# Reordering the attention prologue: projection, weight-splitting and PSUM bank schedule across all engines

A Trainium2 kernel in raw Bass, reviewed for correctness before it was run.

## The reference

~~~python
import numpy as np
import jax
import jax.numpy as jnp
def _softmax(x, axis=-1):
    return jax.nn.softmax(x, axis=axis)
def _gelu(x):
    return jax.nn.gelu(x, approximate=True)
def _silu(x):
    return jax.nn.silu(x)
def _sigmoid(x):
    return jax.nn.sigmoid(x)
def _layernorm(x, axis=-1, eps=1e-05):
    m = jnp.mean(x, axis=axis, keepdims=True)
    v = jnp.var(x, axis=axis, keepdims=True)
    return (x - m) / jnp.sqrt(v + eps)
def _scatter_add(tgt, idx, src, axis=0):
    return tgt.at[idx].add(src)
def _segment_sum(src, seg, n):
    return jax.ops.segment_sum(src, seg, n)
kernel_name = 'mk_xattn_ffn_d1_seqx_r4_265f0b'
def setup_inputs(seed: int=0):
    np.random.seed(seed)
    _w = jnp.asarray
    def _rec_inputs():
        import jax
        import jax.numpy as jnp
        _rk = jax.random.key(seed)
        x = 7.22e-05 + 1 * jax.random.normal(jax.random.fold_in(_rk, 1), (8, 112, 512), jnp.float32)
        _lenS = 112 - jax.random.randint(jax.random.fold_in(_rk, 7), (8,), 0, max(1, 112 // 4) + 1, jnp.int32)
        _lenS2 = 375 - jax.random.randint(jax.random.fold_in(_rk, 8), (8,), 0, max(1, 375 // 4) + 1, jnp.int32)
        _ctx_512P = jax.random.normal(jax.random.fold_in(_rk, 11), (8, 16, 128), jnp.float32)
        _ctx_512c = jax.random.dirichlet(jax.random.fold_in(_rk, 511), 0.3 * jnp.ones((16,), jnp.float32), (8, 375))
        _ctx_512t = jnp.einsum('bsk,bkd->bsd', _ctx_512c, _ctx_512P)
        _ctx_512t = _ctx_512t * jax.lax.rsqrt(jnp.mean(jnp.square(_ctx_512t)) + 1e-12) * 0.953939
        ctx_512 = -0.000514642 + 1.00011 * (_ctx_512t + 0.3 * jax.random.normal(jax.random.fold_in(_rk, 611), (8, 375, 128), jnp.float32))
        return (x, ctx_512)
    x, ctx_512 = _rec_inputs()
    def _L0_xattn_setup():
        import jax, jax.numpy as jnp
        import numpy as np
        B, S, H, NH, L = (2, 512, 512, 16, 128)
        HD = H // NH
        key = jax.random.key(seed)
        k1, k2, k3, k4, k5 = jax.random.split(key, 5)
        scale = 0.02
        return {'q': jax.random.normal(k1, (B, S, H), dtype=jnp.float32), 'latent_kv': jax.random.normal(k2, (B, S, L), dtype=jnp.float32), 'Wq': jax.random.normal(k3, (H, H), dtype=jnp.float32) * scale, 'Wkv_expand': jax.random.normal(k4, (2 * H, L), dtype=jnp.float32) * scale, 'Wout': jax.random.normal(k5, (H, H), dtype=jnp.float32) * scale}
    _L0_xattn_all = _L0_xattn_setup()
    _L0_xattn_in = {k: v for k, v in _L0_xattn_all.items() if k in ('Wq', 'Wkv_expand', 'Wout')}
    del _L0_xattn_all
    def _L0_ffn_setup():
        import jax, jax.numpy as jnp
        import numpy as np
        TOP_K = 2
        key = jax.random.key(seed)
        ks = jax.random.split(key, 6)
        B, S, H, F, E = (1, 512, 512, 352, 8)
        Fs = 2 * F
        std = jnp.float32(0.02)
        return {'hidden_states': jax.random.normal(ks[0], (B, S, H), jnp.float32), 'gate_weight': jax.random.normal(ks[1], (E, H), jnp.float32) * std, 'gate_up_weights': jax.random.normal(ks[2], (E, 2 * F, H), jnp.float32) * std, 'down_weights': jax.random.normal(ks[3], (E, H, F), jnp.float32) * std, 'shared_gate_up': jax.random.normal(ks[4], (2 * Fs, H), jnp.float32) * std, 'shared_down': jax.random.normal(ks[5], (H, Fs), jnp.float32) * std}
    _L0_ffn_all = _L0_ffn_setup()
    _L0_ffn_in = {k: v for k, v in _L0_ffn_all.items() if k in ('gate_weight', 'gate_up_weights', 'down_weights', 'shared_gate_up', 'shared_down')}
    del _L0_ffn_all
    return {'x': x, 'ctx_512': ctx_512, 'L0_xattn_Wq': _L0_xattn_in['Wq'], 'L0_xattn_Wkv_expand': _L0_xattn_in['Wkv_expand'], 'L0_xattn_Wout': _L0_xattn_in['Wout'], 'L0_ffn_gate_weight': _L0_ffn_in['gate_weight'], 'L0_ffn_gate_up_weights': _L0_ffn_in['gate_up_weights'], 'L0_ffn_down_weights': _L0_ffn_in['down_weights'], 'L0_ffn_shared_gate_up': _L0_ffn_in['shared_gate_up'], 'L0_ffn_shared_down': _L0_ffn_in['shared_down']}
def reference(x, ctx_512, L0_xattn_Wq, L0_xattn_Wkv_expand, L0_xattn_Wout, L0_ffn_gate_weight, L0_ffn_gate_up_weights, L0_ffn_down_weights, L0_ffn_shared_gate_up, L0_ffn_shared_down):
    import jax
    import jax.numpy as jnp
    def _L0_xattn_ref(q, latent_kv, Wq, Wkv_expand, Wout):
        import jax, jax.numpy as jnp
        import numpy as np
        B, S, H, NH, L = (2, 512, 512, 16, 128)
        HD = H // NH
        b, sq, _ = q.shape
        sk = latent_kv.shape[1]
        qp = q @ Wq.T
        kv = latent_kv @ Wkv_expand.T
        k, v = jnp.split(kv, 2, axis=-1)
        qh = qp.reshape(b, sq, NH, HD).transpose(0, 2, 1, 3)
        kh = k.reshape(b, sk, NH, HD).transpose(0, 2, 1, 3)
        vh = v.reshape(b, sk, NH, HD).transpose(0, 2, 1, 3)
        inv_sqrt_d = 1.0 / jnp.sqrt(jnp.float32(HD))
        scores = jnp.einsum('bhqd,bhkd->bhqk', qh, kh) * inv_sqrt_d
        causal = jnp.tril(jnp.ones((sq, sk), dtype=bool))
        scores = jnp.where(causal, scores, jnp.finfo(scores.dtype).min)
        attn = jax.nn.softmax(scores, axis=-1)
        out = jnp.einsum('bhqk,bhkd->bhqd', attn, vh)
        out = out.transpose(0, 2, 1, 3).reshape(b, sq, H)
        return out @ Wout.T
    def _L0_ffn_ref(hidden_states, gate_weight, gate_up_weights, down_weights, shared_gate_up, shared_down):
        import jax, jax.numpy as jnp
        import numpy as np
        TOP_K = 2
        B, S, H = hidden_states.shape
        E, twoF, _ = gate_up_weights.shape
        F = twoF // 2
        T = B * S
        x = hidden_states.reshape(T, H)
        logits = x @ gate_weight.T
        scores = jax.nn.softmax(logits, axis=-1)
        topk_w, topk_idx = jax.lax.top_k(scores, TOP_K)
        combine = jnp.zeros((T, E), x.dtype).at[jnp.arange(T)[:, None], topk_idx].add(topk_w)
        gu = jnp.einsum('th,efh->tef', x, gate_up_weights)
        act = jax.nn.silu(gu[..., :F]) * gu[..., F:]
        y = jnp.einsum('tef,te,ehf->th', act, combine, down_weights)
        Fs = shared_gate_up.shape[0] // 2
        sgu = x @ shared_gate_up.T
        sact = jax.nn.silu(sgu[:, :Fs]) * sgu[:, Fs:]
        y = y + sact @ shared_down.T
        return y.reshape(B, S, H)
    x = x + _L0_xattn_ref(_layernorm(x, axis=-1), ctx_512, L0_xattn_Wq, L0_xattn_Wkv_expand, L0_xattn_Wout)
    x = x + _L0_ffn_ref(_layernorm(x, axis=-1), L0_ffn_gate_weight, L0_ffn_gate_up_weights, L0_ffn_down_weights, L0_ffn_shared_gate_up, L0_ffn_shared_down)
    return x
_drawn_inputs = setup_inputs
def setup_inputs(seed=0):
    import zlib
    import numpy as np
    out = dict(_drawn_inputs(seed))
    spreads = {}
    factors = {'L0_xattn_Wq': 8.0,
     'L0_ffn_gate_weight': 5.505,
     'L0_ffn_gate_up_weights': 4.622,
     'L0_ffn_down_weights': 4.645,
     'L0_ffn_shared_gate_up': 3.661,
     'L0_ffn_shared_down': 3.662}
    for name, (base, spread) in spreads.items():
        noise = np.random.default_rng([zlib.crc32(name.encode()), seed]).standard_normal(out[name].shape)
        drawn = base * np.exp(spread * noise) if base else spread * noise
        out[name] = jnp.asarray(drawn.astype(out[name].dtype))
    for name, factor in factors.items():
        out[name] = (out[name] * factor).astype(out[name].dtype)
    return out
~~~

## The kernel before

This version passed the check below.

Parts that the change does not touch are left out, as marked.

~~~python
import numpy as np
import concourse.bass as bass
from concourse import mybir
from concourse.alu_op_type import AluOpType as ALU
ACT = mybir.ActivationFunctionType
F32 = mybir.dt.float32
U32 = mybir.dt.uint32
I32 = mybir.dt.int32
F32R = mybir.dt.float32r
AX = mybir.AxisListType
P = 128
LN_EPS = 1e-5
MASKED = -3.0e38
class SbufMap:
    def __init__(self, nc):
        self.nc = nc
        self.at = -(-nc.sbuf_base // 32) * 32
    def region(self, nbytes):
        start, self.at = self.at, self.at + -(-nbytes // 32) * 32
        assert self.at <= self.nc.sbuf_usable_end, self.at
        return start
    def tensor(self, name, shape, dtype=F32):
# ... lines 23 to 29 left out
def build(nc, x, ctxT, wqT, wkvT, woT, gateT, guT, dnT, sguT, sdnT, out):
    NB, SQ, H = x.shape
    L = ctxT.shape[0]
    C = H // P
    HD = 32
    NH = H // HD
    R = P // HD
    E = guT.shape[0]
    F = dnT.shape[1]
    FS = sdnT.shape[0]
    T = NB * SQ
    TOPK = 2
    NT = (TOPK * T + E * (P - 1)) // P
    BLK = 4
    NBLK = NB // BLK
    W = BLK * SQ
    NX = T // P
    XB = (BLK, NX - BLK)
    X0 = (0, BLK)
    XC = tuple(slice(X0[t] * P, (X0[t] + XB[t]) * P) for t in range(NBLK))
    WX = tuple(n * P for n in XB)
    RING = 2 * P
    assert NX * P == T and NX == 7
    FK = [(k, min(P, F - k)) for k in range(0, F, P)]
    FSK = [(k, min(P, FS - k)) for k in range(0, FS, P)]
    NJ = len(FSK)
    ND = NJ - 1
    assert all(w == P for _, w in FSK[:ND]) and FSK[ND][1] == P // 2
    SCALE = float(np.float32(1.0) / np.sqrt(np.float32(HD)))
    assert L == P and NT == 21 and NB == 8 and R == 4
    m = SbufMap(nc)
    GU, DN = C * 2 * F, len(FK) * H
# ... lines 62 to 89 left out
    SD_BUF = (0, 1, 2, 0, 2, 1)
# ... lines 91 to 107 left out
    RP = 2
# ... lines 109 to 119 left out
    XW = H + 8
# ... lines 121 to 176 left out
    bank = [nc.alloc_psum_tensor(f"bank{i}", [P, 512], F32) for i in range(8)]
    S = bank[0:4]
    A, B, CC, D = bank[4:8]
    xs_dram = nc.dram_tensor("xs_dram", [NT * P, XW], F32, kind="Internal")
# ... lines 181 to 197 left out
    s = {n: nc.alloc_semaphore(f"s_{n}") for n in names}
    with nc.Block() as block:
        @block.sync
        def _(sp):
# ... lines 202 to 209 left out
            sp.dma_start(xres[:, 1, :], x_rows[P:2 * P, :]).then_inc(s["xt1"], 16)
            sp.dma_start(xres[:, 2:BLK, :], tiles_of(x_rows, 2, BLK)).then_inc(s["xt2"], 16)
            for c in range(C):
                sp.dma_start(w_q[:, c, :], wqT[c * P:(c + 1) * P, :]).then_inc(s[f"wq{c}"], 16)
# ... lines 214 to 244 left out
            def next_sg(j):
                sp.wait_ge(s["sg"], NBLK * (j - 1))
                load_sg(j)
            def next_sd(j):
# ... lines 249 to 276 left out
            sp.dma_start(dest[:, :, :], xs_dram[:, H:H + 2].bitcast(U32).rearrange("(n p) o -> p n o", p=P),
                         allow_slow_non_contiguous=True).then_inc(s["dest"], 16)
            sp.wait_ge(s["sg"], NBLK * NJ)
            for e in range(E - n_late, E):
                load_dn(e, s["we_late"])
# ... lines 282 to 297 left out
        def _(pool):
# ... lines 299 to 303 left out
            own(pool.memset(ident[:, :], 0.0))
            pool.affine_select(out=ident[:, :], in_=ident[:, :], compare_op=ALU.not_equal, fill=1.0, base=0,
                               pattern=[[-1, P]], channel_multiplier=1).then_inc(s["const"], 1)
            pool.memset(minus_half[:, :], -0.5).then_inc(s["const"], 1)
# ... lines 308 to 310 left out
            own(pool.memset(mask[:, :, :], 0.0))
            pool.affine_select(out=mask[:, :, :], in_=mask[:, :, :], compare_op=ALU.is_ge, fill=MASKED, base=0,
                               pattern=[[0, C], [-1, SQ]], channel_multiplier=1).then_inc(s["const"], 1)
            pool.wait_ge(s["const"], 3)
            def normalised(b, r):
                pool.wait_ge(s["rr"], R * b + r + 1)
                pool.tensor_tensor(prob[r][:, :, :], prob[r][:, :, :],
                                   rrow[:, r, :].unsqueeze(2).to_broadcast([SQ, C, SQ]), ALU.mult)\
                    .then_inc(s["prob3"], 1)
            def rstd(n, stats, var, rs, mv, own_sem, done):
                pool.wait_ge(s[stats], n + 1)
                pool.tensor_scalar(var[:, n, :], mv[:, n, 1:2], LN_EPS, 1.0, ALU.add, ALU.mult).then_inc(s[own_sem], 1)
                pool.wait_ge(s[own_sem], n + 1)
                pool.tensor_tensor(rs[:, n, :], var[:, n, :], minus_half[:, :], ALU.pow).then_inc(s[done], 1)
            rstd(0, "st1", var1, rstd1, mv1, "rs1a", "rs1b")
            for n in range(1, NX):
                rstd(n, "st1", var1, rstd1, mv1, "rs1a", "rs1b")
            pool.wait_ge(s["xn"], NX)
            pool.wait_ge(s["wo"], 16)
            for c in range(C):
                pool.tensor_copy(w_o2[0][:, c, :], w_o[:, c, :]).then_inc(s["wo_hi"], 1)
            for c in range(C):
                pool.wait_ge(s["wo_hi"], c + 1)
                pool.tensor_tensor(w_o2[1][:, c, :], w_o[:, c, :], w_o2[0][:, c, :].bitcast(F32), ALU.subtract)\
                    .then_inc(s["wo_lo"], 1)
            def constants():
                own(pool.memset(tri[:, :], 1.0))
                own(pool.affine_select(out=tri[:, :], in_=tri[:, :], compare_op=ALU.is_gt, fill=0.0, base=0,
                                       pattern=[[1, P]], channel_multiplier=-1))
                own(pool.memset(ones[:, :], 1.0))
                own(pool.iota(down8[:, :, :], [[0, NX], [-1, E]], base=E, channel_multiplier=0,
                              allow_small_or_imprecise_dtypes=True))
                own(pool.memset(below[:, :, :], 1.0))
                own(pool.affine_select(out=below[:, :, :], in_=below[:, :, :], compare_op=ALU.is_gt, fill=0.0, base=0,
                                       pattern=[[1, E], [-1, E]], channel_multiplier=0))
                own(pool.iota(thresh[:, :, :], [[0, E], [P, T // P]], base=0, channel_multiplier=0,
# ... lines 347 to 350 left out
                own(pool.memset(x2n[:, :, H:XW], 0.0))
                pool.iota(token, [[P, NX], [0, 1]], base=0, channel_multiplier=1).then_inc(s["tok"], 1)
            def apply2(n):
                pool.wait_ge(s["rs2b"], n + 1)
                pool.tensor_scalar(x2n[:, n, 0:H], xres[:, n, :], mv2[:, n, 0:1], rstd2[:, n, :],
                                   ALU.subtract, ALU.mult).then_inc(s["x2n"], 1)
            for n in range(NB):
                if n >= 3:
                    rstd(n - 3, "st2", var2, rstd2, mv2, "rs2a", "rs2b")
                    apply2(n - 3)
                for r in range(RP, R):
                    normalised(n, r)
                if n == 1:
                    constants()
            for n in (NX - 2, NX - 1):
                rstd(n, "st2", var2, rstd2, mv2, "rs2a", "rs2b")
            pool.wait_ge(s["zero"], 16)
            pool.wait_ge(s["x2n"], NX)
            pool.wait_ge(s["pos"], 2)
            pool.wait_ge(s["tok"], 1)
            def scatter(k, sem):
                for n in range(NX):
                    pool.indirect_dma_start(
                        out=xs_dram[:, :], out_offset=bass.IndirectOffsetOnAxis(ap=slot_i[:, k, n:n + 1], axis=0),
                        in_=x2n[:, n, :], in_offset=None).then_inc(s[sem], 16)
            scatter(0, "scat1")
            pool.wait_ge(s["scat1"], 16 * NX)
# ... lines 378 to 382 left out
            for i in range(NT):
# ... lines 384 to 386 left out
                pool.indirect_dma_start(
                    out=out[:, :], out_offset=bass.IndirectOffsetOnAxis(ap=dest[:, i, 0:1], axis=0),
                    in_=y_sb[i % 2][:, :], in_offset=None, compute_op=ALU.add).then_inc(s["yst"], 16)
        @block.tensor
        def _(pe):
            def transposes(dst, src):
                for c in range(C):
                    ins = pe.transpose(dst[:, c * P:(c + 1) * P], src[:, c * P:(c + 1) * P], ident[:, :])
                return ins
            def product(dst, terms, start=True, stop=True, first=0, last=None):
                passes = [(a[i], b[j]) for a, b in terms for i, j in ((1, 0), (0, 1), (0, 0))]
                for n, (a, b) in list(enumerate(passes))[first:last]:
                    ins = pe.matmul(dst, a, b, start=start and n == 0, stop=stop and n == len(passes) - 1)
                return ins
            def both(pair, *at):
                return tuple(t[at] for t in pair)
            every = slice(None)
            def t1(n, bank_):
                pe.wait_ge(s["xn"], n + 1)
                transposes(bank_, xn[n % 2]).then_inc(s["T1"], 1)
            def q_proj(k, j, bank_):
                product(bank_[:, 0:WX[k]], [(both(w_q2, every, c, slice(j * P, (j + 1) * P)), both(xnT[k], every, c, every))
                                        for c in range(C)]).then_inc(s["Q"], 1)
            def q_part(c, j, cols, bank_):
                return product(bank_[:, cols], [(both(w_q2, every, c, slice(j * P, (j + 1) * P)), both(xnT[0], every, c, cols))],
                               start=c == 0, stop=c == C - 1)
            def k_proj(k, j, bank_):
                product(bank_[:, 0:W], [(both(w_kv2, every, slice(j * P, (j + 1) * P)),
                                         both(ctx2, every, slice(k * BLK, (k + 1) * BLK), every))]).then_inc(s["K"], 1)
# ... lines 416 to 418 left out
            def out_proj(n, first, last):
                pe.wait_ge(s["oT_hi"], n + 2)
                pe.wait_ge(s["oT_lo"], n + 2)
                at = n * P % RING
                ins = product(D[:, :], [(both(oT, every, c, slice(at, at + P)), both(w_o2, every, c, every))
# ... lines 424 to 429 left out
            def scores(b):
                k, cols, q_cols = b // BLK, slice(b % BLK * SQ, (b % BLK + 1) * SQ), slice(b * SQ, (b + 1) * SQ)
                pe.wait_ge(s["QT"], C * (k + 1))
                pe.wait_ge(s["KT"], C * (k + 1))
                if b == 0:
                    pe.wait_ge(s["pmask"], 2)
                else:
                    pe.wait_ge(s["exp"], R * (b - 1) + RP)
                for r in range(RP):
                    pe.matmul(S[r][0:SQ, 0:C * SQ], ident_r[:, :], mask_r[:, :, :], start=True, stop=False)
                for r, c in [(r, c) for c in range(C) for r in range(R)]:
                    rows = slice(HD * r, HD * (r + 1))
                    ins = pe.matmul(S[r][0:SQ, c * SQ:(c + 1) * SQ], qT[rows, c, q_cols], kT[k][rows, c, cols],
                                    start=r >= RP, stop=r >= RP or c == C - 1)
                    if c == C - 1:
                        ins.then_inc(s["S"], 1)
            def shared_gu(j, t, halves=(0, 1)):
                k, w = FSK[j]
                n = NBLK * j + t
                dst = (S[2 * t], S[2 * t + 1])
                if t == 0 and halves[0] == 0:
                    pe.wait_ge(s["wsg_hi"], j + 1)
                    pe.wait_ge(s["wsg_lo"], j + 1)
                if j >= 1:
                    pe.wait_ge(s["sact"], n - NBLK + 1)
                for h in halves[0:-(-2 * w // P)]:
                    ins = product(dst[h][:, 0:WX[t]], [(both(w_sg2[j % 2], every, c, slice(h * P, (h + 1) * P)),
                                                    both(x2T, every, c, XC[t])) for c in range(C)])
                if halves[-1] == 1:
                    ins.then_inc(s["sg"], 1)
            def keep_busy(banks, times):
                with pe.Fori(0, times):
                    for b in banks:
                        pe.transpose(b[:, 0:P], ident[:, :], ident[:, :])
            pe.wait_ge(s["const"], 1)
            keep_busy((A, B, CC, D), 6)
            t1(0, S[0])
            for what in ("ctx_hi", "ctx_lo", "wkv_hi", "wkv_lo"):
                pe.wait_ge(s[what], 1)
            for j in range(C):
                k_proj(0, j, bank[4 + j])
            t1(1, S[1])
            keep_busy(S[2:4], 6)
            first, second = slice(0, 2 * P), slice(2 * P, 4 * P)
            for c in range(C):
                pe.wait_ge(s["wq_hi"], c + 1)
                pe.wait_ge(s["wq_lo"], c + 1)
                if c == 0:
                    pe.wait_ge(s["xnT_hi"], 2)
                    pe.wait_ge(s["xnT_lo"], 2)
                for j in range(C):
                    if c == 0:
                        pe.wait_ge(s["KT"], j + 1)
                    q_part(c, j, first, bank[4 + j])
                if c in (1, 2):
                    t1(c + 1, S[c + 1])
            pe.wait_ge(s["xnT_hi"], BLK)
            pe.wait_ge(s["xnT_lo"], BLK)
            for j in range(C):
                for c in range(C):
                    ins = q_part(c, j, second, bank[4 + j])
                ins.then_inc(s["Q"], 1)
                if j >= 1:
                    t1(BLK + j - 1, S[j - 1])
            pe.wait_ge(s["wkv_hi"], 2)
            pe.wait_ge(s["wkv_lo"], 2)
            pe.wait_ge(s["QT"], C - 1)
            v_proj(0)
            pe.wait_ge(s["xnT_hi"], NX)
            pe.wait_ge(s["xnT_lo"], NX)
            scores(0)
            pe.wait_ge(s["ctx_hi"], 2)
            pe.wait_ge(s["ctx_lo"], 2)
            k_proj(1, 0, CC)
            q_proj(1, 0, D)
            def fill(j):
                pe.wait_ge(s["QT"], C + j)
                q_proj(1, j, D)
                pe.wait_ge(s["KT"], C + j)
                if j >= 2:
                    pe.wait_ge(s["oT_hi"], 1)
                    pe.wait_ge(s["oT_lo"], 1)
                k_proj(1, j, CC)
            for b in range(NB):
                if b + 1 < NB:
                    pe.wait_ge(s["mask"], R * (b + 1))
                    scores(b + 1)
                else:
                    pe.wait_ge(s["mask"], R * NB)
                    pe.wait_ge(s["x2T_hi"], BLK)
                    pe.wait_ge(s["x2T_lo"], BLK)
                    shared_gu(0, 0, (0,))
                if b == 1:
                    fill(2)
                for r in range(R):
                    if r == 2 and b <= 1:
                        fill((1, 3)[b])
                    if r == 1 and b >= 2:
                        pe.wait_ge(s["QT"], C * NBLK)
                        if b >= 3:
                            pe.wait_ge(s["x1"], b - 2)
                        if b == 2:
                            pe.wait_ge(s["wo_hi"], C)
                            pe.wait_ge(s["wo_lo"], C)
                        out_proj(b - 2, 0, 7)
                    if r == 1 and b >= 3:
                        t2(b - 3, CC)
                    if r == 3 and b >= 2:
                        out_proj(b - 2, 7, 9)
                    if r < RP:
                        pe.wait_ge(s["prob"], RP * b + r + 1)
                    else:
                        pe.wait_ge(s["prob3"], (R - RP) * b + r - RP + 1)
                    if r == 0:
                        pe.wait_ge(s["Vs"], b + 1)
                    if r >= 2:
                        pe.wait_ge(s["probT"], R * b + r - 1)
                    for c in range(C):
                        ins = pe.transpose((A, B)[r % 2][0:SQ, c * SQ:(c + 1) * SQ], prob[r][:, c, :],
                                           ident[0:SQ, 0:SQ])
                    ins.then_inc(s["PT"], 1)
                if b >= 2:
                    out_proj(b - 2, 9, 3 * C)
                pe.wait_ge(s["KT"], C + 2 if b == 0 else C * NBLK)
                if b >= 3:
                    pe.wait_ge(s["x2T_hi"], b - 2)
                    pe.wait_ge(s["x2T_lo"], b - 2)
                for h in range(NH):
                    r, c = h % R, h // R
                    if c == 0:
                        pe.wait_ge(s["probT"], R * b + r + 1)
                    ins = pe.matmul(CC[HD * r:HD * (r + 1), c * SQ:(c + 1) * SQ], v_sb[:, h * HD:(h + 1) * HD],
                                    probT[r][:, c, :], start=True, stop=True)
                ins.then_inc(s["O"], 1)
                if b + 1 < NB:
                    v_proj(b + 1)
# ... lines 566 to 569 left out
            def t_x(i):
# ... lines 571 to 573 left out
                ins.then_inc(s["Tx"], 1)
            out_bank = (B, CC, D, A)
            def shared_down(j, t, tiles=slice(None)):
                pe.wait_ge(s["wsd_hi"], j + 1)
                pe.wait_ge(s["wsd_lo"], j + 1)
                pe.wait_ge(s["sact_hi"], NBLK * j + t + 1)
                pe.wait_ge(s["sact_lo"], NBLK * j + t + 1)
                for i in range(XB[t])[tiles]:
                    if t > 0:
                        pe.wait_ge(s["sres"], NX * j + i + 1)
                    elif j > 0:
                        pe.wait_ge(s["sres"], NX * (j - 1) + i + 1 + (BLK if i < XB[1] else 0))
                    if i == BLK - 1 and j == 0:
                        pe.wait_ge(s["rt"], 1)
                    if i == BLK - 1 and j == 1:
                        pe.wait_ge(s["rk"], 2)
                    n = X0[t] + i
                    ins = product(out_bank[i][:, :], [(both(act_s2[t], every, slice(i * P, (i + 1) * P)),
                                                       both(w_sd2[SD_BUF[j]], every, every))], stop=j < ND - 1)
                    if j == ND - 1:
                        cols = slice(n * P, (n + 1) * P)
                        pe.wait_ge(s["wsd_hi"], NJ)
                        pe.wait_ge(s["wsd_lo"], NJ)
                        pe.wait_ge(s["sact_hi"], NBLK * ND + t + 1)
                        pe.wait_ge(s["sact_lo"], NBLK * ND + t + 1)
                        pe.matmul(out_bank[i][:, :], act_p[:, cols], w_sd2[SD_BUF[ND]][1][:, :], start=False, stop=False)
                        ins = pe.matmul(out_bank[i][:, :], act_p[:, cols], w_sd2[SD_BUF[ND]][0][:, :], start=False, stop=True)
                    ins.then_inc(s["sdn"], 1)
            def logits(t):
                product((CC, D)[t][0:E, 0:WX[t]], [(both(w_gate2, every, c, every), both(x2T, every, c, XC[t]))
                                                   for c in range(C)]).then_inc(s["lgT"], 1)
            pe.wait_ge(s["oT_lo"], NB)
            pe.wait_ge(s["wg_hi"], 1)
            pe.wait_ge(s["wg_lo"], 1)
# ... lines 608 to 617 left out
            shared_gu(1, 0, (1,))
            pe.wait_ge(s["lgs"], NBLK)
            for n in range(NX):
                ins = pe.transpose(A[:, n * E:(n + 1) * E], lgT[:, n * P:(n + 1) * P], ident[0:E, 0:E])
# ... lines 622 to 642 left out
            shared_down(ND - 1, 0)
            pe.wait_ge(s["sact"], NBLK * NJ)
            t_x(0)
            shared_down(ND - 1, 1, slice(0, XB[1] - 1))
# ... lines 647 to 721 left out
        def _(act):
# ... lines 723 to 726 left out
            def hi(dst, src, sem):
                copy_out(dst, src, sem)
            def put_xnT(n, bank_):
                act.wait_ge(s["T1"], n + 1)
                at = n % BLK * P
                hi(xnT[n // BLK][0][:, :, at:at + P], as_chunks(bank_, P), "xnT_hi")
            def put_qT(k, j, bank_):
                act.wait_ge(s["Q"], C * k + j + 1)
                act.activation(qT[:, j, XC[k]], bank_[:, 0:WX[k]], ACT.Copy, scale=SCALE).then_inc(s["QT"], 1)
            def put_kT(k, j, bank_):
                act.wait_ge(s["K"], C * k + j + 1)
                copy_out(kT[k][:, j, :], bank_[:, 0:W], "KT")
# ... lines 739 to 741 left out
            def put_x2T(n, bank_):
                act.wait_ge(s["T2"], n + 1)
                hi(x2T[0][:, :, n * P:(n + 1) * P], as_chunks(bank_, P), "x2T_hi")
            def sg_hi(j):
                act.wait_ge(s[f"wsg{j % 2}"], 32 * (j // 2 + 1))
                w2 = 2 * FSK[j][1]
                hi(w_sg2[j % 2][0][:, :, 0:w2], w_sg[j % 2][:, :, 0:w2], "wsg_hi")
            def sd_hi(j):
                act.wait_ge(s[f"wsd{SD_BUF[j]}"], 16 * sum(P // FSK[i][1] for i in range(j + 1) if SD_BUF[i] == SD_BUF[j]))
                hi(w_sd2[SD_BUF[j]][0][:, :], w_sd[SD_BUF[j]][:, :], "wsd_hi")
            def exps(b, r):
# ... lines 753 to 755 left out
                for c in range(C):
                    src = S[r][0:SQ, c * SQ:(c + 1) * SQ] if r < RP else score[r][:, c, :]
                    ins = act.activation(prob[r][:, c, :], src, ACT.Exp, bias=negmax[:, r, c:c + 1],
                                         accum_out=rowsum[:, r, c:c + 1])
# ... lines 760 to 763 left out
            def put_oT(b):
                parts = ring_parts(b)
                for n, (to, of) in enumerate(parts):
                    ins = act.activation(oT[0][:, :, to], as_chunks(CC)[:, :, of], ACT.Copy)
                ins.then_inc(s["oT_hi"], 1)
            def ctx_hi(k):
                act.wait_ge(s[f"ctx{k}"], 16)
                at = slice(k * BLK, (k + 1) * BLK)
                hi(ctx2[0][:, at, :], ctx[:, at, :], "ctx_hi")
            ctx_hi(0)
            def wkv_hi(sem, at):
                act.wait_ge(s[sem], 16)
                hi(w_kv2[0][:, at], w_kv[:, at], "wkv_hi")
            def wq_hi(c):
                act.wait_ge(s[f"wq{c}"], 16)
                hi(w_q2[0][:, c, :], w_q[:, c, :], "wq_hi")
            wkv_hi("wkeys", slice(0, H))
            put_xnT(0, S[0])
            put_kT(0, 0, bank[4])
            put_kT(0, 1, bank[5])
            wq_hi(0)
            put_kT(0, 2, bank[6])
            put_xnT(1, S[1])
            put_kT(0, 3, bank[7])
            for c in range(1, C):
                wq_hi(c)
            put_xnT(2, S[2])
            wkv_hi("wvals", slice(H, 2 * H))
            put_xnT(3, S[3])
            ctx_hi(1)
            for j in range(C):
                put_qT(0, j, bank[4 + j])
                if j >= 1:
                    put_xnT(BLK + j - 1, S[j - 1])
            put_v(0)
            for r in range(R):
                exps(0, r)
                if r == 0:
                    put_kT(1, 0, CC)
                if r == 2:
                    put_qT(1, 0, D)
            for b in range(NB):
                if b == 2:
                    act.wait_ge(s["wgate"], 16)
                    hi(w_gate2[0][:, :, :], w_gate[:, :, :], "wg_hi")
                if b == 1:
                    put_qT(1, 2, D)
                put_pT(b, 0)
                if b == 0:
                    put_pT(b, 1)
                if b + 1 < NB:
                    exps(b + 1, 0)
                if b >= 3:
                    put_x2T(b - 3, CC)
                for r in range(2 if b == 0 else 1, R):
                    put_pT(b, r)
                if b + 1 < NB:
                    exps(b + 1, 1)
                if b == 1:
                    put_qT(1, 3, D)
                    sg_hi(0)
                    sd_hi(0)
                if b == NB - 1:
                    sg_hi(1)
                    sd_hi(1)
                act.wait_ge(s["O"], b + 1)
                put_oT(b)
                if b + 1 < NB:
                    exps(b + 1, 2)
                    exps(b + 1, 3)
            def shared_silu(j, t):
                w = FSK[j][1]
                act.wait_ge(s["sg"], NBLK * j + t + 1)
                act.activation(silu_s[t][0:w, :], S[2 * t][0:w, 0:WX[t]], ACT.Silu).then_inc(s["ssil"], 1)
            def shared_hi(j, t):
                w = FSK[j][1]
                n = NBLK * j + t
                if 1 <= j < ND:
                    act.wait_ge(s["sdn"], NX * (j - 1) + X0[t] + XB[t])
                act.wait_ge(s["sact"], n + 1)
                if j < ND:
                    hi(act_s2[t][0][:, :], act_s[t][:, :], "sact_hi")
                else:
                    hi(act_p[0:w, XC[t]], silu_s[t][0:w, :], "sact_hi")
            def put_logits(t):
                act.wait_ge(s["lgT"], t + 1)
                copy_out(lgT[:, XC[t]], (CC, D)[t][0:E, 0:WX[t]], "lgs")
            put_x2T(NX - 2, B)
            shared_silu(0, 0)
# ... lines 853 to 857 left out
            put_logits(1)
            sg_hi(2)
            shared_silu(1, 0)
            act.wait_ge(s["rt"], 1)
# ... lines 862 to 919 left out
            act.wait_ge(s["we"], 16 * (3 * E - 2 * n_late))
            act.wait_ge(s["sg"], NBLK * NJ)
            e = expert(0)
            for c in range(C):
# ... lines 924 to 953 left out
        def _(dve):
# ... lines 955 to 958 left out
            def apply(n, dst, mv, rs, ready, done):
                dve.wait_ge(s[ready], n + 1)
                dve.tensor_scalar(dst, xres[:, n, :], mv[:, n, 0:1], rs[:, n, :],
                                  ALU.subtract, ALU.mult).then_inc(s[done], 1)
            def lo(parts, src, hi_sem, value, sem, at):
                dve.wait_ge(s[hi_sem], value)
                hi_, lo_ = (t[at] for t in parts)
                dve.tensor_tensor(lo_, src, hi_.bitcast(F32), ALU.subtract).then_inc(s[sem], 1)
            def as_chunks(b, w=SQ):
                return b[:, 0:C * w].rearrange("p (c q) -> p c q", c=C)
            def stats1(n):
                stats(n, bn1, mv1, "bs1", "st1")
            def apply1(n):
                if n >= 2:
                    dve.wait_ge(s["T1"], n - 1)
                apply(n, xn[n % 2][:, :], mv1, rstd1, "rs1b", "xn")
            def xnT_lo(n, bank_):
                at = n % BLK * P
                lo(xnT[n // BLK], as_chunks(bank_, P), "xnT_hi", n + 1, "xnT_lo", (slice(None), slice(None), slice(at, at + P)))
            def add_attention(n):
                dve.wait_ge(s["op"], n + 1)
# ... lines 980 to 984 left out
            def x2T_lo(n, bank_):
                lo(x2T, as_chunks(bank_, P), "x2T_hi", n + 1, "x2T_lo", (slice(None), slice(None), slice(n * P, (n + 1) * P)))
            def sg_lo(j):
                at = (slice(None), slice(None), slice(0, 2 * FSK[j][1]))
                lo(w_sg2[j % 2], w_sg[j % 2][at], "wsg_hi", j + 1, "wsg_lo", at)
            def sd_lo(j):
                at = (whole, whole)
                lo(w_sd2[SD_BUF[j]], w_sd[SD_BUF[j]][at], "wsd_hi", j + 1, "wsd_lo", at)
            def masked(b, r):
                dve.wait_ge(s["S"], R * b + r + 1)
# ... lines 995 to 1000 left out
            def normalised(b, r):
                dve.wait_ge(s["exp"], R * b + r + 1)
                dve.reciprocal(rrow[:, r, :], rowsum[:, r, :]).then_inc(s["rr"], 1)
                if r >= RP:
                    return
                dve.wait_ge(s["rr"], R * b + r + 1)
                dve.tensor_tensor(prob[r][:, :, :], prob[r][:, :, :],
                                  rrow[:, r, :].unsqueeze(2).to_broadcast([SQ, C, SQ]), ALU.mult)\
                   .then_inc(s["prob"], 1)
            whole = slice(None)
            def put_qT(j):
                dve.wait_ge(s["Q"], C + j + 1)
                dve.tensor_scalar(qT[:, j, XC[1]], D[:, 0:WX[1]], SCALE, None, ALU.mult).then_inc(s["QT"], 1)
            def put_kT(j):
                dve.wait_ge(s["K"], C + j + 1)
                dve.tensor_copy(kT[1][:, j, :], CC[:, 0:W]).then_inc(s["KT"], 1)
            def put_v(n):
                dve.wait_ge(s["V"], n + 1)
                dve.tensor_copy(v_sb[:, :], A[0:SQ, :]).then_inc(s["Vs"], 1)
            def oT_lo(b):
                dve.wait_ge(s["oT_hi"], b + 1)
                for to, of in ring_parts(b):
                    ins = dve.tensor_tensor(oT[1][:, :, to], as_chunks(CC)[:, :, of], oT[0][:, :, to].bitcast(F32), ALU.subtract)
                ins.then_inc(s["oT_lo"], 1)
            dve.wait_ge(s["x0"], 16)
            stats1(0)
            def ctx_lo(k):
                dve.wait_ge(s[f"ctx{k}"], 16)
# ... lines 1029 to 1033 left out
            dve.tensor_copy(mask_r[:, :, :], mask[:, :, :]).then_inc(s["pmask"], 1)
            apply1(0)
            def wkv_lo(n):
                at = (whole, slice(n * H, (n + 1) * H))
                lo(w_kv2, w_kv[at], "wkv_hi", n + 1, "wkv_lo", at)
            def wq_lo(c):
                lo(w_q2, w_q[:, c, :], "wq_hi", c + 1, "wq_lo", (whole, c, whole))
            wkv_lo(0)
            dve.wait_ge(s["xt1"], 16)
            stats1(1)
            xnT_lo(0, S[0])
            apply1(1)
            dve.wait_ge(s["xt2"], 16)
            stats1(2)
            wq_lo(0)
            xnT_lo(1, S[1])
            wq_lo(1)
            stats1(3)
            apply1(2)
            wq_lo(2)
            apply1(3)
            wq_lo(3)
            xnT_lo(2, S[2])
            xnT_lo(3, S[3])
            dve.wait_ge(s["xrest"], 16)
            stats1(4)
            stats1(5)
            wkv_lo(1)
            apply1(4)
            stats1(6)
            apply1(5)
            ctx_lo(1)
            xnT_lo(4, S[0])
            apply1(6)
            xnT_lo(5, S[1])
            xnT_lo(6, S[2])
            for r in range(R):
                masked(0, r)
            for r in range(R - 1):
                normalised(0, r)
            masked(1, 0)
            masked(1, 1)
            normalised(0, R - 1)
            for b in range(NB):
                if b + 1 < NB:
                    masked(b + 1, 2)
                if b >= 3:
                    x2T_lo(b - 3, CC)
                if b + 1 < NB:
                    masked(b + 1, 3)
                if b == 0:
                    put_qT(1)
                if b <= 1:
                    put_kT(b + 1)
                if b == 2:
                    lo(w_gate2, w_gate[:, :, :], "wg_hi", 1, "wg_lo", (whole, whole, whole))
                if b >= 2:
                    add_attention(b - 2)
                if b + 1 < NB:
                    normalised(b + 1, 0)
                    if b == 1:
                        put_kT(3)
                    put_v(b + 1)
                    if b == 1:
                        sg_lo(0)
                        sd_lo(0)
                oT_lo(b)
                if b == NB - 1:
                    apply2(NX - 2)
                if b + 1 < NB:
                    normalised(b + 1, 1)
                    normalised(b + 1, 2)
                    if b + 2 < NB:
                        masked(b + 2, 0)
                        masked(b + 2, 1)
                    normalised(b + 1, 3)
                if b == NB - 1:
                    sg_lo(1)
                    sd_lo(1)
            add_attention(NX - 1)
            x2T_lo(NX - 2, B)
            apply2(NX - 1)
            def shared_act(j, t):
                k, w = FSK[j]
                n = NBLK * j + t
                dve.wait_ge(s["ssil"], n + 1)
                if 1 <= j < ND:
                    dve.wait_ge(s["sdn"], NX * (j - 1) + X0[t] + XB[t])
                up = S[2 * t + 1][0:w, 0:WX[t]] if 2 * w > P else S[2 * t][w:2 * w, 0:WX[t]]
                to = act_s[t] if j < ND else silu_s[t]
                dve.tensor_tensor(to[0:w, :], up, silu_s[t][0:w, :], ALU.mult).then_inc(s["sact"], 1)
                if j < ND:
                    lo(act_s2[t], act_s[t][:, :], "sact_hi", n + 1, "sact_lo", (whole, whole))
                else:
                    dve.wait_ge(s["sact_hi"], n + 1)
                    dve.tensor_tensor(act_p[w:2 * w, XC[t]], silu_s[t][0:w, :], act_p[0:w, XC[t]].bitcast(F32), ALU.subtract)\
                        .then_inc(s["sact_lo"], 1)
            def add_shared(j, t, first=0, last=None):
                for i in range(XB[t])[first:last]:
                    n = X0[t] + i
# ... lines 1134 to 1199 left out
            link(dve.tensor_reduce(eid_f[:, :], started[:, :, :], AX.X, ALU.add))
            dve.tensor_scalar(eid[:, :], eid_f[:, :], -1.0, None, ALU.add).then_inc(s["pos"], 1)
            for j in range(2, ND):
                for t in range(NBLK):
# ... lines 1204 to 1219 left out
            def expert_act(i):
                dve.wait_ge(s["esil"], i + 1)
                dve.tensor_tensor(act_e[:, :], S[1][:, 0:F], silu_e[:, :], ALU.mult).then_inc(s["eact"], 1)
            def aT_lo(i):
                lo(actT_split, S[3][:, 0:P], "aT_hi", i + 1, "aT_lo", (whole, whole))
# ... lines 1225 to 1249 left out
def kernel(x, ctx_512, L0_xattn_Wq, L0_xattn_Wkv_expand, L0_xattn_Wout, L0_ffn_gate_weight,
# ... lines 1251 to 1271 left out
    args = [nc.dram_tensor(n, a.shape, F32, kind="ExternalInput").ap() for n, a in arrays.items()]
    tokens, width = x.shape[0] * x.shape[1], x.shape[2]
    out = nc.dram_tensor("out", [tokens + P, width], F32, kind="ExternalOutput").ap()
# ... lines 1275 to 1278 left out
~~~

## The change

The change tightens the start of the kernel so the tensor engine waits less before and during the first attention batches. Transposes, weight splits and the second block's Q and K projections are issued earlier. `q_proj(1, 1, ...)` moves to bank B so it need not wait for D, and the first shared-FFN weight splits move into the prologue. The Pool engine's split of the output weights is delayed and cut in two, and the wait for the second block's transposed activations moves down to just before the projection that consumes them.

~~~diff
--- before.py
+++ after.py
@@ -324,13 +324,13 @@
                 pool.tensor_tensor(rs[:, n, :], var[:, n, :], minus_half[:, :], ALU.pow).then_inc(s[done], 1)
             rstd(0, "st1", var1, rstd1, mv1, "rs1a", "rs1b")
             for n in range(1, NX):
                 rstd(n, "st1", var1, rstd1, mv1, "rs1a", "rs1b")
-            pool.wait_ge(s["xn"], NX)
+            pool.wait_ge(s["wsd_lo"], 1)
             pool.wait_ge(s["wo"], 16)
             for c in range(C):
                 pool.tensor_copy(w_o2[0][:, c, :], w_o[:, c, :]).then_inc(s["wo_hi"], 1)
-            for c in range(C):
+            def wo_lo(c):
                 pool.wait_ge(s["wo_hi"], c + 1)
                 pool.tensor_tensor(w_o2[1][:, c, :], w_o[:, c, :], w_o2[0][:, c, :].bitcast(F32), ALU.subtract)\
                     .then_inc(s["wo_lo"], 1)
             def constants():
@@ -359,8 +359,11 @@
                     rstd(n - 3, "st2", var2, rstd2, mv2, "rs2a", "rs2b")
                     apply2(n - 3)
                 for r in range(RP, R):
                     normalised(n, r)
+                if n == 0:
+                    for c in range(C):
+                        wo_lo(c)
                 if n == 1:
                     constants()
             for n in (NX - 2, NX - 1):
                 rstd(n, "st2", var2, rstd2, mv2, "rs2a", "rs2b")
@@ -466,11 +469,12 @@
             t1(0, S[0])
             for what in ("ctx_hi", "ctx_lo", "wkv_hi", "wkv_lo"):
                 pe.wait_ge(s[what], 1)
             for j in range(C):
+                if j == C - 1:
+                    t1(1, S[1])
                 k_proj(0, j, bank[4 + j])
-            t1(1, S[1])
-            keep_busy(S[2:4], 6)
+            keep_busy(S[2:4], 3)
             first, second = slice(0, 2 * P), slice(2 * P, 4 * P)
             for c in range(C):
                 pe.wait_ge(s["wq_hi"], c + 1)
                 pe.wait_ge(s["wq_lo"], c + 1)
@@ -480,10 +484,11 @@
                 for j in range(C):
                     if c == 0:
                         pe.wait_ge(s["KT"], j + 1)
                     q_part(c, j, first, bank[4 + j])
-                if c in (1, 2):
-                    t1(c + 1, S[c + 1])
+                if c == 2:
+                    t1(2, S[2])
+                    t1(3, S[3])
             pe.wait_ge(s["xnT_hi"], BLK)
             pe.wait_ge(s["xnT_lo"], BLK)
             for j in range(C):
                 for c in range(C):
@@ -494,23 +499,16 @@
             pe.wait_ge(s["wkv_hi"], 2)
             pe.wait_ge(s["wkv_lo"], 2)
             pe.wait_ge(s["QT"], C - 1)
             v_proj(0)
-            pe.wait_ge(s["xnT_hi"], NX)
-            pe.wait_ge(s["xnT_lo"], NX)
             scores(0)
             pe.wait_ge(s["ctx_hi"], 2)
             pe.wait_ge(s["ctx_lo"], 2)
             k_proj(1, 0, CC)
+            pe.wait_ge(s["xnT_hi"], NX)
+            pe.wait_ge(s["xnT_lo"], NX)
             q_proj(1, 0, D)
-            def fill(j):
-                pe.wait_ge(s["QT"], C + j)
-                q_proj(1, j, D)
-                pe.wait_ge(s["KT"], C + j)
-                if j >= 2:
-                    pe.wait_ge(s["oT_hi"], 1)
-                    pe.wait_ge(s["oT_lo"], 1)
-                k_proj(1, j, CC)
+            q_proj(1, 1, B)
             for b in range(NB):
                 if b + 1 < NB:
                     pe.wait_ge(s["mask"], R * (b + 1))
                     scores(b + 1)
@@ -518,13 +516,25 @@
                     pe.wait_ge(s["mask"], R * NB)
                     pe.wait_ge(s["x2T_hi"], BLK)
                     pe.wait_ge(s["x2T_lo"], BLK)
                     shared_gu(0, 0, (0,))
-                if b == 1:
-                    fill(2)
+                if b == 0:
+                    pe.wait_ge(s["KT"], C + 1)
+                    k_proj(1, 1, CC)
                 for r in range(R):
-                    if r == 2 and b <= 1:
-                        fill((1, 3)[b])
+                    if r == 1 and b == 0:
+                        pe.wait_ge(s["QT"], C + 2)
+                    if r == 2 and b == 0:
+                        q_proj(1, 2, D)
+                        pe.wait_ge(s["KT"], C + 2)
+                        k_proj(1, 2, CC)
+                    if r == 2 and b == 1:
+                        pe.wait_ge(s["QT"], C + 3)
+                        q_proj(1, 3, D)
+                        pe.wait_ge(s["KT"], C + 3)
+                        pe.wait_ge(s["oT_hi"], 1)
+                        pe.wait_ge(s["oT_lo"], 1)
+                        k_proj(1, 3, CC)
                     if r == 1 and b >= 2:
                         pe.wait_ge(s["QT"], C * NBLK)
                         if b >= 3:
                             pe.wait_ge(s["x1"], b - 2)
@@ -549,9 +559,9 @@
                                            ident[0:SQ, 0:SQ])
                     ins.then_inc(s["PT"], 1)
                 if b >= 2:
                     out_proj(b - 2, 9, 3 * C)
-                pe.wait_ge(s["KT"], C + 2 if b == 0 else C * NBLK)
+                pe.wait_ge(s["KT"], C + 3 if b == 0 else C * NBLK)
                 if b >= 3:
                     pe.wait_ge(s["x2T_hi"], b - 2)
                     pe.wait_ge(s["x2T_lo"], b - 2)
                 for h in range(NH):
@@ -781,21 +791,26 @@
             put_xnT(0, S[0])
             put_kT(0, 0, bank[4])
             put_kT(0, 1, bank[5])
             wq_hi(0)
+            put_xnT(1, S[1])
+            wq_hi(1)
             put_kT(0, 2, bank[6])
-            put_xnT(1, S[1])
             put_kT(0, 3, bank[7])
-            for c in range(1, C):
-                wq_hi(c)
+            wq_hi(2)
+            wq_hi(3)
             put_xnT(2, S[2])
+            put_xnT(3, S[3])
             wkv_hi("wvals", slice(H, 2 * H))
-            put_xnT(3, S[3])
             ctx_hi(1)
             for j in range(C):
                 put_qT(0, j, bank[4 + j])
-                if j >= 1:
+                if j == 0:
+                    sg_hi(0)
+                else:
                     put_xnT(BLK + j - 1, S[j - 1])
+                if j == 1:
+                    sd_hi(0)
             put_v(0)
             for r in range(R):
                 exps(0, r)
                 if r == 0:
@@ -805,25 +820,23 @@
             for b in range(NB):
                 if b == 2:
                     act.wait_ge(s["wgate"], 16)
                     hi(w_gate2[0][:, :, :], w_gate[:, :, :], "wg_hi")
-                if b == 1:
-                    put_qT(1, 2, D)
                 put_pT(b, 0)
                 if b == 0:
                     put_pT(b, 1)
                 if b + 1 < NB:
                     exps(b + 1, 0)
+                if b == 0:
+                    put_qT(1, 2, D)
                 if b >= 3:
                     put_x2T(b - 3, CC)
                 for r in range(2 if b == 0 else 1, R):
                     put_pT(b, r)
                 if b + 1 < NB:
                     exps(b + 1, 1)
                 if b == 1:
                     put_qT(1, 3, D)
-                    sg_hi(0)
-                    sd_hi(0)
                 if b == NB - 1:
                     sg_hi(1)
                     sd_hi(1)
                 act.wait_ge(s["O"], b + 1)
@@ -1009,9 +1022,9 @@
                    .then_inc(s["prob"], 1)
             whole = slice(None)
             def put_qT(j):
                 dve.wait_ge(s["Q"], C + j + 1)
-                dve.tensor_scalar(qT[:, j, XC[1]], D[:, 0:WX[1]], SCALE, None, ALU.mult).then_inc(s["QT"], 1)
+                dve.tensor_scalar(qT[:, j, XC[1]], B[:, 0:WX[1]], SCALE, None, ALU.mult).then_inc(s["QT"], 1)
             def put_kT(j):
                 dve.wait_ge(s["K"], C + j + 1)
                 dve.tensor_copy(kT[1][:, j, :], CC[:, 0:W]).then_inc(s["KT"], 1)
             def put_v(n):
@@ -1042,18 +1055,18 @@
             dve.wait_ge(s["xt1"], 16)
             stats1(1)
             xnT_lo(0, S[0])
             apply1(1)
-            dve.wait_ge(s["xt2"], 16)
-            stats1(2)
             wq_lo(0)
             xnT_lo(1, S[1])
             wq_lo(1)
+            dve.wait_ge(s["xt2"], 16)
+            stats1(2)
+            wq_lo(2)
             stats1(3)
             apply1(2)
-            wq_lo(2)
+            wq_lo(3)
             apply1(3)
-            wq_lo(3)
             xnT_lo(2, S[2])
             xnT_lo(3, S[3])
             dve.wait_ge(s["xrest"], 16)
             stats1(4)
@@ -1064,28 +1077,31 @@
             apply1(5)
             ctx_lo(1)
             xnT_lo(4, S[0])
             apply1(6)
+            sg_lo(0)
             xnT_lo(5, S[1])
+            sd_lo(0)
             xnT_lo(6, S[2])
             for r in range(R):
                 masked(0, r)
             for r in range(R - 1):
                 normalised(0, r)
+            put_qT(1)
             masked(1, 0)
             masked(1, 1)
             normalised(0, R - 1)
             for b in range(NB):
                 if b + 1 < NB:
                     masked(b + 1, 2)
                 if b >= 3:
                     x2T_lo(b - 3, CC)
+                if b == 0:
+                    put_kT(1)
                 if b + 1 < NB:
                     masked(b + 1, 3)
                 if b == 0:
-                    put_qT(1)
-                if b <= 1:
-                    put_kT(b + 1)
+                    put_kT(2)
                 if b == 2:
                     lo(w_gate2, w_gate[:, :, :], "wg_hi", 1, "wg_lo", (whole, whole, whole))
                 if b >= 2:
                     add_attention(b - 2)
@@ -1093,11 +1109,8 @@
                     normalised(b + 1, 0)
                     if b == 1:
                         put_kT(3)
                     put_v(b + 1)
-                    if b == 1:
-                        sg_lo(0)
-                        sd_lo(0)
                 oT_lo(b)
                 if b == NB - 1:
                     apply2(NX - 2)
                 if b + 1 < NB:
~~~

## The check

The check is the build for the chip, then a run in the instruction-level simulator with its race detector on. The run must end, and the outputs must be finite and agree with the reference within bounds. The ways it can end:

A. it passes
B. a data race: two accesses to the same memory (SBUF, PSUM or DRAM) that nothing orders, a PSUM bank conflict among them
C. a semaphore race: a wait that different increments can meet, or an increment or clear that is not ordered with a wait and can change what the wait sees
D. deadlock or hang: instructions wait on each other for ever, whether the build finds the cycle, the simulator stops, or the run times out
E. NaN or inf turns up in an output or on the way
F. wrong values: finite, but they differ from the reference by more than the check allows
G. a read of memory that was never written or still holds another tile's data, or an access out of bounds
H. the build refuses the kernel: no space, an operand or instruction that the hardware rules do not allow, or a check of the builder such as low-precision accumulation
I. the chip stops the program with an error

## The review, before the run

**Least trusted place: `scores(0)` without the `xnT` waits.**
The old code waited for `xnT_hi >= NX` and `xnT_lo >= NX` before `scores(0)`. The new code places both waits after `scores(0)` and `k_proj(1, 0, CC)`. They protected the data in `xnT[1]`, but also the banks: `t1(4, S[0])`, `t1(5, S[1])` and `t1(6, S[2])` put their results where `scores(0)` writes.

The readers of those banks are ACT `put_xnT(4..6)` and DVE `xnT_lo(4..6)`. What still orders them before `scores(0)`:
- The waits inside `scores(0)` are `QT >= 4`, `KT >= 4` and `pmask >= 2`. The visible `pmask` increment is a mask copy, long before. `v_proj(0)` is preceded only by `wkv_hi/lo >= 2` and `QT >= 3`.
- S[0] is covered. `t1(6)` waited for `xn >= 7`, so `apply1(6)` is done, and DVE runs `xnT_lo(4, S[0])` before it. That in turn waited for `xnT_hi >= 5`.
- S[1], ACT side, is covered. `put_xnT(5, S[1])` precedes `put_qT(0, 3)`, which makes QT 4.
- S[1], DVE side, is open. `xnT_lo(5, S[1])` comes after `apply1(6)` and the newly inserted `sg_lo(0)`. No semaphore PE has waited on follows it.
- S[2] is open on both engines. ACT issues `put_xnT(6, S[2])` after `put_qT(0, 3)`, so `QT >= 4` does not include it. `xnT_lo(6, S[2])` is later still, behind `sd_lo(0)`.
- S[3] is covered by `xnT_hi/lo >= BLK`.

PE goes from `t1(6)` through a three-pass `v_proj(0)` straight into `scores(0)`. That writes S[1] with the mask matmul and S[2] with its `c == 0` product. ACT only starts on S[2] once T1 reaches 7, and DVE follows ACT. The overlap is real, not merely formal: a write-after-read race on PSUM, with TensorE writing a bank that ACT or DVE is reading. The Trainium skill's PSUM page calls that a collision, which the hardware does not arbitrate. It would also damage tiles 5 and 6 of `xnT[1]`.

**Second-block projections, checked safe.**
- Bank B: `put_qT(0, 1)` is covered by `QT >= 4`. DVE `put_qT(1)` reads B after `Q >= 6`, and PE waits `QT >= C + 2` before the `r == 1` transpose into B.
- QT increments 5 (ACT) and 6 (DVE) may now come in either order. PE never waits for 5; `QT >= 6` needs both.
- Bank D: `q_proj(1, 2, D)` follows `QT >= 6`; `q_proj(1, 3, D)` follows `QT >= 7`.
- Bank CC: KT 5, 6 and 7 gate `k_proj(1, 1)`, `k_proj(1, 2)` and the batch 0 output. `oT_hi/lo >= 1` plus `KT >= 7` gate `k_proj(1, 3)`.

**Deadlock.**
- `t1(1)` before `k_proj(0, 3)`: ACT needs K 2, then T1 2, then K 3 and 4, which matches PE.
- `t1(2)` and `t1(3)` after `c == 2` need `xn >= 4`. DVE gets there through `wq_lo(3)`, which needs only ACT's `wq_hi(3)`.
- DVE `put_kT(2)` needs K 7, which PE issues at `r == 2` after `put_kT(1)` and `prob >= 2`, both earlier on DVE.
- ACT `put_qT(1, 2, D)` in batch 0 needs Q 7, which depends on QT 6 and `prob` values already in progress.
- Pool waits `wsd_lo >= 1` before its first `normalised`; DVE reaches `sd_lo(0)` without Pool's later work. `wo_hi/lo` reach 4 before PE needs them at `b == 2`.

**Remaining doubt.** Early `sg_hi(0)` and `sd_hi(0)` rely on early DMA loads and on `w_sg2` and `w_sd2` not sharing space with live prologue buffers. Those lines are not shown. Shapes, dtypes and arithmetic are unchanged, so numerics are not a separate worry.

Chances: A 8%, B 82%, C 2%, D 4%, E 0.5%, F 2%, G 1%, H 0.5%, I 0%.
Forecast: B

## The result

The version failed with a data race.

~~~text
PsumBankConflict: PSUM bank conflict (core 0): PE WRITE(bank1) and the earlier DVE READ(bank1) both use PSUM bank 1, partitions 0-31, and nothing orders them: the earlier instruction is DVE instruction #38 and engine PE is only synchronized with DVE instructions through #36. Two engines may not access one 2048-byte PSUM bank within the same 32-partition quadrant at the same time, reads included and whether or not their bytes overlap (here partitions 0-127 on DVE and 0-111 on PE): the bank is one single-ported RAM per partition and the hardware does not arbitrate. On trn2 the NEFF runs to completion and NRT reports TRAINIUM_NC_ERROR_TYPE_PSUM_COLLISION (NRT_EXEC_COMPLETED_WITH_ERR, code 1004), a colliding read can return corrupted data and a colliding Activation or DVE write is mostly dropped; measured for every pairing of a PE write, an Activation read or write and a DVE read or write in one block, clean across quadrants and across banks. Order the two with a semaphore wait, or put them on different banks. (neuron-cc's scheduler fences such pairs, in a pass concourse does not run; Tile serializes the accesses to each PSUM bank.)
Prior Instruction I-4291 : DVE TensorTensor wait:S[s_xnT_hi]>=6 out=[dt.float32r@xnT1_lo_99_set+128:[[1536, 128], [384, 4], [1, 128]]] in=[dt.float32@bank1_set:[[512, 128], [1, 512]], dt.float32@xnT1_hi_98_set+128:[[1536, 128], [384, 4], [1, 128]]] op=AluOpType.subtract  update:S[s_xnT_lo]++1
Current Instruction I-785 :  PE Matmult out=[dt.float32@bank1_set:[[512, 112], [1, 448]]] in=[dt.float32r@mask_r_106_set:[[448, 112], [1, 448]], dt.float32r@ident_r_107_set:[[112, 112], [1, 112]]] start_tensor_calc=True stop_tensor_calc=False tile_size=(128, 128) tile_position=(0, 0) 
~~~

## The repair

A later version passed the same check. Against the failing version:

~~~diff
--- before.py
+++ after.py
@@ -488,30 +488,33 @@
                 if c == 2:
                     t1(2, S[2])
                     t1(3, S[3])
             pe.wait_ge(s["xnT_hi"], BLK)
             pe.wait_ge(s["xnT_lo"], BLK)
             for j in range(C):
                 for c in range(C):
                     ins = q_part(c, j, second, bank[4 + j])
                 ins.then_inc(s["Q"], 1)
-                if j >= 1:
-                    t1(BLK + j - 1, S[j - 1])
+                if j == 1:
+                    t1(4, S[0])
+                if j == 2:
+                    t1(5, S[1])
+                    t1(6, S[2])
             pe.wait_ge(s["wkv_hi"], 2)
             pe.wait_ge(s["wkv_lo"], 2)
             pe.wait_ge(s["QT"], C - 1)
             v_proj(0)
+            pe.wait_ge(s["xnT_hi"], NX)
+            pe.wait_ge(s["xnT_lo"], NX)
             scores(0)
             pe.wait_ge(s["ctx_hi"], 2)
             pe.wait_ge(s["ctx_lo"], 2)
             k_proj(1, 0, CC)
-            pe.wait_ge(s["xnT_hi"], NX)
-            pe.wait_ge(s["xnT_lo"], NX)
             q_proj(1, 0, D)
             q_proj(1, 1, B)
             for b in range(NB):
                 if b + 1 < NB:
                     pe.wait_ge(s["mask"], R * (b + 1))
                     scores(b + 1)
                 else:
                     pe.wait_ge(s["mask"], R * NB)
                     pe.wait_ge(s["x2T_hi"], BLK)
@@ -800,22 +803,24 @@
             wq_hi(3)
             put_xnT(2, S[2])
             put_xnT(3, S[3])
             wkv_hi("wvals", slice(H, 2 * H))
             ctx_hi(1)
             for j in range(C):
                 put_qT(0, j, bank[4 + j])
                 if j == 0:
                     sg_hi(0)
-                else:
-                    put_xnT(BLK + j - 1, S[j - 1])
                 if j == 1:
+                    put_xnT(4, S[0])
                     sd_hi(0)
+                if j == 2:
+                    put_xnT(5, S[1])
+                    put_xnT(6, S[2])
             put_v(0)
             for r in range(R):
                 exps(0, r)
                 if r == 0:
                     put_kT(1, 0, CC)
                 if r == 2:
                     put_qT(1, 0, D)
             for b in range(NB):
                 if b == 2:
@@ -1070,24 +1075,24 @@
             xnT_lo(3, S[3])
             dve.wait_ge(s["xrest"], 16)
             stats1(4)
             stats1(5)
             wkv_lo(1)
             apply1(4)
             stats1(6)
             apply1(5)
             ctx_lo(1)
+            apply1(6)
             xnT_lo(4, S[0])
-            apply1(6)
             sg_lo(0)
             xnT_lo(5, S[1])
+            xnT_lo(6, S[2])
             sd_lo(0)
-            xnT_lo(6, S[2])
             for r in range(R):
                 masked(0, r)
             for r in range(R - 1):
                 normalised(0, r)
             put_qT(1)
             masked(1, 0)
             masked(1, 1)
             normalised(0, R - 1)
             for b in range(NB):
~~~

## Which parts matter

Each of these was run through the same check:

- only the part of the repair at lines 497 to 498 (from `if j >= 1:`) of the failing version: failed with a data race, as before
- only the part of the repair at lines 503 to 503 (from `scores(0)`) of the failing version: passed the check
- only the part of the repair at lines 507 to 508 (from `pe.wait_ge(s["xnT_hi"], NX)`) of the failing version: failed with a data race, as before
- only the part of the repair at lines 809 to 813 (from `else:`) of the failing version: failed with a data race, as before
- only the part of the repair at lines 1079 to 1084 (from `xnT_lo(4, S[0])`) of the failing version: failed with a data race, as before

## Why

**Fault.** The change moves two waits:

`pe.wait_ge(s["xnT_hi"], NX)`
`pe.wait_ge(s["xnT_lo"], NX)`

They stood before `scores(0)` and now stand after `k_proj(1, 0, CC)`. In the new place they still protect the data `q_proj(1, 0, D)` reads from `xnT[1]`. In the old place they did a second job. `t1(4, S[0])`, `t1(5, S[1])` and `t1(6, S[2])` leave transposes in the banks that `scores(0)` writes, and the waits told PE that ACT and DVE had finished reading them.

**How the message comes about.** The DVE instruction waits for `s_xnT_hi>=6`, reads all 512 columns of bank 1 and writes `xnT1_lo` at offset 128. In `xnT_lo(n, bank_)` the wait value is `n + 1` and the offset is `n % BLK * P`, so this is `xnT_lo(5, S[1])`. The PE instruction multiplies `mask_r` with `ident_r` into 448 columns of bank 1: the mask matmul for `r = 1` in `scores(0)`. Later calls first wait for `mask`.

DVE issues `xnT_lo(4, S[0])`, `apply1(6)`, `sg_lo(0)`, `xnT_lo(5, S[1])`, `sd_lo(0)`, `xnT_lo(6, S[2])`. Counting back from #38, `sg_lo(0)` is #37 and `apply1(6)` is #36. PE learned of `apply1(6)` from `pe.wait_ge(s["xn"], n + 1)` in `t1(6, S[2])`. This agrees with "only synchronized with DVE instructions through #36". None of the waits visible before the matmul (`wkv_hi`, `wkv_lo`, `QT`, `KT`, `pmask`) covers #38.

Bank 0 passed because `xnT_lo(4, S[0])` precedes `apply1(6)` on DVE. By the code, bank 2 was open as well. On DVE `xnT_lo(6, S[2])` comes later still. On ACT `put_xnT(6, S[2])` follows `put_qT(0, 3, ...)`, the last increment that `QT >= 4` counts. The tool stopped at bank 1, so no message for bank 2 is shown.

**Repair.** The insertion of the two waits before `scores(0)` passed the check alone, so it is the cure. All seven `xnT_hi` and all seven `xnT_lo` increments must arrive first. Each is attached to the instruction that reads a bank, so ACT's and DVE's reads of `S[0]`, `S[1]` and `S[2]` are finished. This is real ordering, not a silenced check. The PE transposes those increments depend on stand before the waits in PE's order, so the waits close no cycle through them; the run with this part alone ended and passed.

The other four parts each failed with a data race alone:
- Deleting the later pair of waits only removes a duplicate once the new pair is in.
- Issuing `t1(6, S[2])` earlier on PE tells PE nothing about DVE's reads.
- Moving `put_xnT(6, S[2])` ahead of `put_qT(0, 3, ...)` brings ACT's reads under `QT >= 4`, but leaves DVE's open.
- Moving `apply1(6)` before `xnT_lo(4, S[0])` on DVE takes away the accidental cover of bank 0. It then needs other cover, which the restored waits give.

The last three read as scheduling, perhaps to make the restored wait shorter; no timing is shown.

**Not settled.** The messages of the partial runs are not shown, so "as before" does not say which bank they hit. No run shows whether the DVE read and the PE write overlap in time.

## On a chip

Yes, if the two accesses overlap: the Trainium skill's page "PSUM — Partial Sum Buffer" says that a TensorE write and a VectorE read in one bank and quadrant are not arbitrated, that the run ends with status 1004, and that the read can return wrong data, here the low half of tile 5 in `xnT[1]`. If the PE write came wholly before the read, DVE would subtract from mask values with no collision to report. The code leaves the order open; no chip run or timing is shown that says how often they would meet.

## The review in hindsight

The review named the fault and its letter. The deciding step was to treat the moved waits as guarding banks as well as data: "They protected the data in `xnT[1]`, but also the banks". It then asked of each bank which semaphore PE had already waited on. That yielded "S[0] is covered" through `xn >= 7` and "S[1], DVE side, is open", which is the pair the tool reported. The tool's #36 is the `apply1(6)` on which that count rested.

It also separated the ACT side of `S[1]`, covered because `put_xnT(5, S[1])` precedes `put_qT(0, 3)`, from the DVE side. The message, which names DVE and not ACT on bank 1, agrees.

One claim went further than the code allows: "The overlap is real, not merely formal". The race detector reports missing order, not simultaneous access. PE also waits for `QT >= 4` before the mask matmul, so the time between the two depends on durations the review did not compute. The forecast did not need that claim.

## What to carry to other kernels

When a wait is moved later "to where its data is consumed", list every instruction it passes and ask which buffers or PSUM banks those instructions overwrite: a wait on a consumer's completion often guards reuse of the source bank too. For each such buffer or bank, find the last compute access on every other engine, and check that a wait the new writer has already passed must have counted the completion increment of that instruction or of a later one that cannot complete before it. Cover that comes only from the order of neighbouring instructions on one engine, as `apply1(6)` gave bank 0 here, does not extend to readers placed after it.
